# A change to a kernel

A Trainium2 kernel in raw Bass. Each change is traced through the code before it is run; then its result is given, and at the end why.

## The inputs

The reference program's inputs, by name, type and shape:

~~~text
x: float32 [32, 64, 128, 128]
L0_conv_W_Q: float32 [8, 64, 8]
L0_conv_W_K: float32 [8, 64, 8]
L0_conv_W_V: float32 [8, 64, 8]
L0_conv_W_O: float32 [64, 64]
L0_conv_ffn1_w: float32 [64, 64]
L0_conv_ffn1_b: float32 [64]
L0_conv_ffn2_w: float32 [64, 64]
L0_conv_ffn2_b: float32 [64]
L0_conv_g1: float32 [64]
L0_conv_b1: float32 [64]
L0_conv_g2: float32 [64]
L0_conv_b2: float32 [64]
L1_conv_norm1_g: float32 [64]
L1_conv_norm1_b: float32 [64]
L1_conv_fgn_l1_w: float32 [32, 128]
L1_conv_fgn_dw_w: float32 [32, 1, 3, 3]
L1_conv_fgn_gc_w: float32 [32, 32]
L1_conv_fgn_gc_b: float32 [32]
L1_conv_fgn_head_w: float32 [1152, 32]
L1_conv_fgn_head_b: float32 [1152]
L1_conv_norm2_g: float32 [64]
L1_conv_norm2_b: float32 [64]
L1_conv_ffn1_w: float32 [128, 64]
L1_conv_ffn_dw_w: float32 [128, 1, 3, 3]
L1_conv_se1_w: float32 [32, 128]
L1_conv_se1_b: float32 [32]
L1_conv_se2_w: float32 [128, 32]
L1_conv_se2_b: float32 [128]
L1_conv_ffn2_w: float32 [64, 128]
L1_conv_ffn2_b: float32 [64]
~~~

## The kernel

This version passes the check below. Parts that the changes do not touch are left out, as marked.

~~~python
from contextlib import ExitStack
import concourse.bass as bass
from concourse import mybir
F32 = mybir.dt.float32
F32R = mybir.dt.float32r
ALU = mybir.AluOpType
ACT = mybir.ActivationFunctionType
X = mybir.AxisListType.X
P = 128
C = 64
H = W = 128
KX = W // 2 + 1
KG = 33
NH, HD = 8, 8
RPC = 4
CH = RPC * W
NCH = (H // 2) // RPC
NY = 32
FG = 32
NQ = 4
QY = H // NQ
KR = 5
NK = KX // KR
FN = KR * QY
T9 = 9
PI = 3.1415925025939941
HALF_PI = 1.5707963267948966
TINY = 1e-30
SET_LN_EXP = 6
SET_SIGMOID = 2
HEAD_W1H2, HEAD_B1, HEAD_B2, HEAD_W1H1, HEAD_W2H1 = 0, FG, FG + 1, 2 * FG, 3 * FG
HEAD_GROUPS = (HEAD_W1H2, HEAD_W1H1, HEAD_W2H1)
VECS = ["g1", "b1", "f1b", "f2b", "g2", "b2", "n1g", "n1b", "n2g", "n2b", "ob", "gcb", "se2b",
        "se1b", "gate_mul", "gate_add", "minus_b2", "eps", "half_pi", "three", "tiny_mag", "tiny", "se2b3", "f2c"]
NLOADED = VECS.index("eps")
def build(nc, x, vec, tabs, wqkv, wo, f1t, f2, l1t, dwt, gct, head, head_b, w1t, d9, se1t, se2t, w2t, ones, out):
    n_img = x.shape[0]
    ctx = ExitStack()
    with ctx:
        def sb(name, n, parts=P, dtype=F32):
            return ctx.enter_context(nc.sbuf_tensor(name, [parts, n], dtype))
        def sem(name):
            return ctx.enter_context(nc.semaphore(name))
        TB = sb("tables", 3 * P + 130 + 3 * 256 + P)
        o = [0]
        def tab(n):
            o[0] += n
            return TB[:, o[0] - n:o[0]]
        IDN, CEN, ONE = tab(P), tab(P), tab(P)
        DFTW = tab(130)
        DRE, DIM = tab(256), tab(256)
        ICS = tab(256)
        IFW = tab(P)
        V = sb("vectors", len(VECS))
        WQ = sb("w_qkv", 3 * 2 * C)
        WO = sb("w_o", P)
        W1 = sb("w_ffn1", P)
        W2 = sb("w_ffn2", P)
        LW = sb("w_local", NQ * P)
        DW = sb("w_dw", T9)
        GC = sb("w_gate", P)
        HW = sb("w_head", T9 * P)
        NEGI = sb("neg_identity", P, dtype=F32R)
        CW1 = sb("w_conv1", T9 * P, dtype=F32R)
        CW2 = sb("w_conv2", T9 * P, dtype=F32R)
        PR = sb("parts", T9 * P + 2 * FN + 4 * FN, dtype=F32R)
        SE1 = sb("w_se1", FG)
        SE2 = sb("w_se2", P, FG)
        WF = sb("w_out", 2 * P)
        SM = sb("small", 64)
        XC = sb("x_chan", NCH * CH)
        AR = sb("arena", 35844)
        PS = ctx.enter_context(nc.psum_tensor("ps", [P, 8, 512], F32))
        def vec_of(name, parts=P):
            i = VECS.index(name)
            return V[0:parts, i:i + 1]
        def area(off, n):
            return AR[:, off:off + n]
        XP1 = area(0, 8192)
        o[0] = 8192
        def part(n):
            o[0] += n
            return area(o[0] - n, n)
        PROD = part(RPC * 2 * 512)
        PV = [part(RPC * 2 * 512) for _ in range(2)]
        QS = [part(RPC * 384) for _ in range(2)]
        XN = [part(CH) for _ in range(4)]
        SC, EX, PB, OS, Y0, Y1 = (part(CH) for _ in range(6))
        SQ = [part(CH) for _ in range(3)]
        RS = [part(CH) for _ in range(3)]
        XH = [part(CH) for _ in range(3)]
        XT = part(CH)
        MX, SU, RI = part(C), part(C), part(C)
        AF = area(8192, 2 * KG * P)
        RE, IM, MG, TT = (area(16640 + i * KG * H, KG * H) for i in range(4))
        MPW = H + 2
        MP = area(0, (KX + 2) * MPW)
        LPW = QY + 2
        LP = area(8710, (KX + 2) * LPW)
        AC, UU = area(31200, KX * QY), area(13068, KX * QY)
        LOC = area(16640, NQ * KX * QY)
        HWG = PR[:, 0:T9 * P]
        MXF = [PR[:, T9 * P + i * FN:T9 * P + (i + 1) * FN] for i in range(2)]
        LOCP = [PR[:, T9 * P + (2 + i) * FN:T9 * P + (3 + i) * FN] for i in range(4)]
        FMP = area(24960, KX * H)
        PD = [area(8710 + i * T9 * FN, T9 * FN) for i in range(4)]
        EE = [area(14470, T9 * FN), area(33280, T9 * FN)]
        DEN = [area(15910 + i * FN, FN) for i in range(2)]
        RDN = [area(34720 + i * FN, FN) for i in range(4)]
        LSUM, GMUL = SM[:, 40:45], SM[:, 45:46]
        FM2, FP2 = area(0, KG * H), area(4224, KG * H)
        SN, CO = area(8448, KG * H), area(12672, KG * H)
        ZA, ZB = area(16896, C * P), area(25088, C * P)
        BF = area(0, C * P)
        XPW = W + 2
        XP = area(0, (H + 2) * XPW)
        HID = area(16900, H * W)
        o[0] = 33284
        SQE = part(CH)
        RSE = SQE
        XNE = [part(CH) for _ in range(2)]
        XW = [PR[:, i * 6 * XPW:(i + 1) * 6 * XPW] for i in range(2)]
        UE = [part(CH) for _ in range(2)]
        OB = [area(i * CH, CH) for i in range(2)]
        WS = area(2 * CH, 2 * P)
        SUMH = SM[:, 8:8 + NY]
# ... lines 127 to 129 left out
        WN = area((2 * T9 + 1) * P, P)
# ... lines 131 to 168 left out
        s_scores = sem("s_scores")
        s_score_max = sem("s_score_max")
        s_exp_sum = sem("s_exp_sum")
        s_exp_sum_inv = sem("s_exp_sum_inv")
        s_probs = sem("s_probs")
        s_dft_w_made = sem("s_dft_w_made")
        s_dft_h_copied = sem("s_dft_h_copied")
        s_dft_h_made = sem("s_dft_h_made")
        s_mag_squared = sem("s_mag_squared")
        s_re_im_squares = sem("s_re_im_squares")
        s_mag_ln = sem("s_mag_ln")
        s_mag = sem("s_mag")
        s_im_abs = sem("s_im_abs")
        s_phase_den_ln = sem("s_phase_den_ln")
        s_im_factor = sem("s_im_factor")
        s_phase_den = sem("s_phase_den")
        s_mag_done = sem("s_mag_done")
        s_half_tan = sem("s_half_tan")
        s_half_angle = sem("s_half_angle")
        s_phase_den_inv = sem("s_phase_den_inv")
        s_im_sign = sem("s_im_sign")
        s_borders_zeroed = sem("s_borders_zeroed")
        s_phase_done = sem("s_phase_done")
        s_spectrum_padded = sem("s_spectrum_padded")
# ... lines 193 to 251 left out
        s_vec_constants = sem("s_vec_constants")
# ... lines 253 to 259 left out
        def bank(b, n=512, off=0):
            return PS[:, b, off:off + n]
        lay3 = lambda a, n: a.rearrange("p (a b) -> p a b", b=n)
        def later(n, least=1):
            return not isinstance(n, int) or n >= least
        SUM_FIRST, SUM_THEN = (0, 1), (2, 3)
        QKV_BANK = (2, 3, 0, 2)
# ... lines 267 to 302 left out
            def sum_values(rows):
                pvv = PV[u % 2].rearrange("p (m r c) -> p r m c", r=RPC, m=NH)
                for r in rows:
                    for m in range(NH // 2):
                        i = pe.matmul(bank(4, W, r * W), pvv[:, r, m], IDN, start=(r == 0 and m == 0),
                                      stop=(r == RPC - 1 and m == NH // 2 - 1), skip_group_check=True)
                return i
# ... lines 310 to 343 left out
        def rstd(act, im, k, src, dst, var, last_read, ln, done):
            act.wait_ge(var, im * NCH + k + 1)
            if later(k):
                act.wait_ge(last_read, im * NCH + k)
            act.activation(dst, src, ACT.Ln, bias=vec_of("eps")).then_inc(ln, 1)
            act.wait_ge(ln, im * NCH + k + 1)
            act.activation(dst, dst, ACT.Exp, scale=-0.5).then_inc(done, 1)
        def a_act(act, im, k, u, live):
# ... lines 352 to 379 left out
            def take_qkv(rows):
                qsv = QS[u % 2].rearrange("p (j r c) -> p r j c", j=3, r=RPC)
                for r in rows:
                    act.wait_ge(s_qkv_made, im * (NCH * RPC) + RPC * k + r + 1)
                    act.activation(qsv[:, r], bank(QKV_BANK[r], 384).rearrange("p (j c) -> p j c", j=3),
                                   ACT.Copy).then_inc(s_qkv_copied, 1)
# ... lines 386 to 399 left out
            if ff:
                act.wait_ge(s_centred3, im * NCH + k - 2)
                act.activation(SQ[2], bank(7), ACT.Square).then_inc(s_square3, 1)
            if at:
                act.wait_ge(s_attn_projected, im * NCH + k - 1)
                act.activation(Y0, bank(5), ACT.Relu).then_inc(s_attn_relu, 1)
        def a_dve(dve, im, k, u, live):
            qk, sm, _, ff, nm, _ = live
            if sm:
# ... lines 409 to 411 left out
                if later(kk):
                    dve.wait_ge(s_score_exp, im * NCH + kk)
                dve.tensor_reduce(SC, lay3(PROD, HD), X, ALU.add).then_inc(s_scores, 1)
            if qk:
                dve.wait_ge(s_rstd1, im * NCH + k + 1)
                if later(k):
                    dve.wait_ge(s_normed1, im * NCH + k)
                dve.scalar_tensor_tensor(out=XH[0], in0=bank(0), scalar=vec_of("g1"), in1=RS[0],
                                         op0=ALU.mult, op1=ALU.mult).then_inc(s_scaled1, 1)
            if sm:
                kk = k - 1
                dve.wait_ge(s_scores, im * NCH + kk + 1)
                dve.tensor_reduce(MX, sc, X, ALU.max).then_inc(s_score_max, 1)
                dve.wait_ge(s_score_max, im * NCH + kk + 1)
                dve.tensor_tensor(sc, sc, MX.unsqueeze(2).broadcast_to([P, C, NH]), ALU.subtract).then_inc(s_scores_shifted, 1)
            if nm:
                kk = k - 4
# ... lines 429 to 431 left out
                dve.scalar_tensor_tensor(out=XH[2], in0=bank(7), scalar=vec_of("n1g"), in1=RS[2],
                                         op0=ALU.mult, op1=ALU.mult).then_inc(s_scaled3, 1)
            if sm:
                kk = k - 1
                ex = lay3(EX, NH)
                dve.wait_ge(s_score_exp, im * NCH + kk + 1)
                dve.tensor_reduce(SU, ex, X, ALU.add).then_inc(s_exp_sum, 1)
                dve.wait_ge(s_exp_sum, im * NCH + kk + 1)
                dve.reciprocal(RI, SU).then_inc(s_exp_sum_inv, 1)
                dve.wait_ge(s_exp_sum_inv, im * NCH + kk + 1)
                if later(kk):
                    dve.wait_ge(s_pv_products, im * NCH + kk)
                dve.tensor_tensor(lay3(PB, NH), ex, RI.unsqueeze(2).broadcast_to([P, C, NH]), ALU.mult).then_inc(s_probs, 1)
            if ff:
                kk = k - 3
# ... lines 447 to 449 left out
                dve.scalar_tensor_tensor(out=XH[1], in0=bank(6), scalar=vec_of("f2c"), in1=RS[1],
                                         op0=ALU.add, op1=ALU.mult).then_inc(s_scaled2, 1)
                dve.wait_ge(s_scaled2, im * NCH + kk + 1)
                dve.scalar_tensor_tensor(out=XH[1], in0=XH[1], scalar=vec_of("g2"), in1=XC[:, bass.ds(kk * CH, CH)],
                                         op0=ALU.mult, op1=ALU.add).then_inc(s_residual_added, 1)
            if qk:
                q = QS[u % 2].rearrange("p (j g n d) -> p j g n d", j=3, g=2 * RPC, n=NH)
# ... lines 457 to 461 left out
                dve.tensor_tensor(pr, q[:, 0].unsqueeze(3).broadcast_to(shape),
                                  q[:, 1].unsqueeze(2).broadcast_to(shape), ALU.mult).then_inc(s_qk_products, 1)
        def a_pool(pool, im, k, u, live):
            if live[1]:
                kk = k - 1
                pool.wait_ge(s_probs, im * NCH + kk + 1)
                if later(kk, 2):
                    pool.wait_ge(s_attn_summed, im * NCH + kk - 1)
                v = QS[(u - 1) % 2].rearrange("p (j r s m d) -> p j r s m d", j=3, r=RPC, s=2, m=NH)[:, 2]
                pb = PB.rearrange("p (r s n m) -> p r s n m", r=RPC, s=2, n=NH)
# ... lines 472 to 477 left out
                i.then_inc(s_pv_products, 1)
                pool.wait_ge(s_pv_products, im * NCH + kk + 1)
                n = NH // 2 * CH
                pool.tensor_tensor(tile_[:, 0:n], tile_[:, 0:n], tile_[:, n:2 * n], ALU.add).then_inc(s_pv_halved, 1)
        def pipeline(eng, stage, im):
            live = lambda k: tuple(0 <= k - j < NCH for j in range(6))
            for k in range(8):
                stage(eng, im, k, k % 4, live(k))
            with eng.Fori(2, NCH // 4) as k4:
                for u in range(4):
                    stage(eng, im, k4 * 4 + u, u, (True,) * 6)
            for k in range(NCH, NCH + 5):
                stage(eng, im, k, k % 4, live(k))
        B1 = [(i, min(3, C - i)) for i in range(0, C, 3)]
        B2 = [(i, min(4, KG - i)) for i in range(0, KG, 4)]
        NB1, NB2 = len(B1), len(B2)
        GP = 3
        NP = NB2 // GP
        PIECES = [(B2[GP * p][0], sum(n for _, n in B2[GP * p:GP * p + GP])) for p in range(NP)]
        af = AF.rearrange("p (r k m) -> p r k m", r=2, k=KG)
        afc = AF.rearrange("p (r k g c) -> p r k g c", r=2, k=KG, g=2)
        def piece(a, p):
            return a[:, PIECES[p][0] * H:(PIECES[p][0] + PIECES[p][1]) * H]
        def b_pe(pe, im):
            pe.wait_ge(s_pixels_copied, (im + 1) * NCH)
# ... lines 503 to 508 left out
                                  stop=(j == n - 1), skip_group_check=True)
                i.then_inc(s_dft_w_made, 1)
            pe.wait_ge(s_dft_w_copied[0], (im + 1) * (NB1 // 2))
            pe.wait_ge(s_dft_w_copied[1], (im + 1) * (NB1 // 2))
            for g, (k0, n) in enumerate(B2):
                if g >= 4:
                    pe.wait_ge(s_dft_h_copied, im * NB2 + g - 3)
                for j in range(n):
                    a, b = af[:, 0, k0 + j], af[:, 1, k0 + j]
                    for ri in range(2):
                        dst = bank(2 * (g % 4) + ri, H, j * H)
                        pe.matmul(dst, a, DRE[:, ri * H:(ri + 1) * H], start=(j == 0), stop=False,
                                  skip_group_check=True)
                        i = pe.matmul(dst, b, DIM[:, ri * H:(ri + 1) * H], start=False, stop=(j == n - 1),
                                      skip_group_check=True)
                i.then_inc(s_dft_h_made, 1)
        def b1_evac(eng, im, me, copy):
            for g, (c0, n) in enumerate(B1):
                if g % 2 == me:
                    eng.wait_ge(s_dft_w_made, im * NB1 + g + 1)
                    src = bank(g % 4, n * 130).rearrange("p (c r k) -> p r k c", c=n, r=2)
                    for h in range(2):
                        i = copy(afc[:, :, :, h, c0:c0 + n], src[:, :, 32 * h:32 * h + KG])
                    i.then_inc(s_dft_w_copied[me], 1)
        def b_act(act, im):
            b1_evac(act, im, 0, lambda o_, i_: act.activation(o_, i_, ACT.Copy))
            def power(dst, src, p, expo, bias, ready, ln, done):
                act.wait_ge(ready, im * NP + p + 1)
                act.activation(piece(dst, p), piece(src, p), ACT.Ln, bias=vec_of(bias)).then_inc(ln, 1)
                act.wait_ge(ln, im * NP + p + 1)
                act.activation(piece(dst, p), piece(dst, p), ACT.Exp, scale=expo).then_inc(done, 1)
            def magnitude(p):
                power(MG, MG, p, 0.5, "tiny", s_mag_squared, s_mag_ln, s_mag)
            def absolute(p):
                act.wait_ge(s_mag_squared, im * NP + p + 1)
                act.activation(piece(TT, p), piece(IM, p), ACT.Abs).then_inc(s_im_abs, 1)
            def inverse(p):
                power(TT, TT, p, -1.0, "tiny", s_phase_den, s_phase_den_ln, s_phase_den_inv)
            for g, (k0, n) in enumerate(B2):
                act.wait_ge(s_dft_h_made, im * NB2 + g + 1)
                act.activation(RE[:, k0 * H:(k0 + n) * H], bank(2 * (g % 4), n * H), ACT.Copy)
                act.activation(IM[:, k0 * H:(k0 + n) * H], bank(2 * (g % 4) + 1, n * H), ACT.Copy).then_inc(s_dft_h_copied, 1)
                if g % GP == GP - 1:
                    p = g // GP
                    act.wait_ge(s_dft_h_copied, im * NB2 + g + 1)
                    act.activation(piece(MG, p), piece(RE, p), ACT.Square)
                    act.activation(piece(TT, p), piece(IM, p), ACT.Square).then_inc(s_re_im_squares, 1)
                elif g % GP == 0 and g:
                    absolute(g // GP - 1)
                    magnitude(g // GP - 1)
                elif g % GP == 1 and g > 1:
                    inverse(g // GP - 1)
            absolute(NP - 1)
            magnitude(NP - 1)
            inverse(NP - 1)
            for p in range(NP):
                act.wait_ge(s_im_sign, im * NP + p + 1)
                act.activation(piece(IM, p), piece(IM, p), ACT.Copy, scale=-4.0).then_inc(s_im_factor, 1)
            for p in range(NP):
                act.wait_ge(s_phase_den, im * NP + p + 1)
                act.activation(piece(MG, p), piece(MG, p), ACT.Identity, bias=vec_of("tiny_mag")).then_inc(s_mag_done, 1)
                act.wait_ge(s_half_tan, im * NP + p + 1)
                act.activation(piece(RE, p), piece(RE, p), ACT.Arctan).then_inc(s_half_angle, 1)
        def b_dve(dve, im):
            b1_evac(dve, im, 1, lambda o_, i_: dve.tensor_copy(o_, i_))
            def sums(p):
                dve.wait_ge(s_re_im_squares, im * NP + p + 1)
                dve.tensor_tensor(piece(MG, p), piece(MG, p), piece(TT, p), ALU.add).then_inc(s_mag_squared, 1)
            def denominator(p):
                dve.wait_ge(s_im_abs, im * NP + p + 1)
                dve.tensor_scalar(piece(IM, p), piece(IM, p), 0.0, 0.5, ALU.is_ge, ALU.subtract).then_inc(s_im_sign, 1)
                dve.wait_ge(s_mag, im * NP + p + 1)
                dve.tensor_tensor(piece(TT, p), piece(TT, p), piece(MG, p), ALU.add).then_inc(s_phase_den, 1)
            def half_tan(p):
                dve.wait_ge(s_phase_den_inv, im * NP + p + 1)
                dve.scalar_tensor_tensor(out=piece(RE, p), in0=piece(RE, p), scalar=TINY, in1=piece(TT, p),
                                         op0=ALU.add, op1=ALU.mult).then_inc(s_half_tan, 1)
            for p in range(NP):
                sums(p)
                denominator(p)
                half_tan(p)
            dve.wait_ge(s_dft_h_made, (im + 1) * NB2)
            dve.memset(mp[:, 0:KX + 2:KX + 1, :], 0.0).then_inc(s_borders_zeroed, 1)
            dve.memset(mp[:, 1:KX + 1, 0:MPW:MPW - 1], 0.0).then_inc(s_borders_zeroed, 1)
            dve.memset(lp[:, 0:KX + 2:KX + 1, :], 0.0).then_inc(s_borders_zeroed, 1)
            for p in range(NP):
                dve.wait_ge(s_half_angle, im * NP + p + 1)
                dve.wait_ge(s_im_factor, im * NP + p + 1)
                dve.scalar_tensor_tensor(out=piece(RE, p), in0=piece(RE, p), scalar=0.5 * HALF_PI, in1=piece(IM, p),
                                         op0=ALU.subtract, op1=ALU.mult).then_inc(s_phase_done, 1)
        mp = MP.rearrange("p (k y) -> p k y", y=MPW)
        lp = LP.rearrange("p (k y) -> p k y", y=LPW)
        xpv = XP.rearrange("p (r c) -> p r c", c=XPW)
        def b_sync(sp, im):
            sp.wait_ge(s_dft_h_made, (im + 1) * NB2)
            for p, (k0, n) in enumerate(PIECES):
                for lo, src, ready in ((0, MG, s_mag_done), (C, RE, s_phase_done)):
                    sp.wait_ge(ready, im * NP + p + 1)
                    v = lay3(src, H)
                    k1 = max(k0, 1)
                    sp.dma_start(mp[lo:lo + C, 1 + k0:1 + k0 + n, 1:1 + H], v[0:C, k0:k0 + n]).then_inc(s_spectrum_padded, 16)
                    sp.dma_start(mp[lo:lo + C, 33 + k1:33 + k0 + n, 1:1 + H], v[C:P, k1:k0 + n]).then_inc(s_spectrum_padded, 16)
        C1R = 13
        NC1 = KX // C1R
        def c_pe(pe, im):
            pe.wait_ge(s_spectrum_padded, (im + 1) * (64 * NP))
            pe.wait_ge(s_borders_zeroed, (im + 1) * 3)
            for g in range(NC1):
# ... lines 617 to 625 left out
        CUT = [0] + [C1R * (g + 1) - 1 for g in range(NC1 - 1)] + [KX]
        FIRST = 3
        def cut(a, g):
            return a[:, CUT[g] * QY:CUT[g + 1] * QY]
        def c_act(act, im):
            load_set(act, SET_SIGMOID)
            for g in range(NC1 + 1):
                if g < NC1:
                    act.wait_ge(s_local_made, im * NC1 + g + 1)
                    act.activation(lp[:, 1 + g * C1R:1 + (g + 1) * C1R], lay3(bank(g % 2, C1R * LPW), LPW),
                                   ACT.Copy).then_inc(s_local_copied, 1)
                if g >= 1:
                    act.wait_ge(s_dw_taps, (im * NC1 + g) * T9)
                    act.activation(cut(UU, g - 1), cut(AC, g - 1), ACT.Relu, bias=vec_of("three")).then_inc(s_local_relu3, 1)
            act.wait_ge(s_gate_logit, im + 1)
            act.activation(SM[:, 1:2], bank(2, 1), ACT.Sigmoid, bias=vec_of("gcb"),
                           scale=1.0 / (6 * KX * H)).then_inc(s_gate, 1)
            act.wait_ge(s_gate_factor, im + 1)
            act.activation(HWG, HW[:, :], ACT.Copy, scale=GMUL).then_inc(s_head_part1, 1)
        def c_dve(dve, im):
            dve.wait_ge(s_borders_zeroed, (im + 1) * 3)
            a3 = lay3(AC, QY)
            def swish(g):
                dve.wait_ge(s_local_relu3, im * NC1 + g + 1)
                dve.scalar_tensor_tensor(out=cut(AC, g), in0=cut(UU, g), scalar=6.0, in1=cut(AC, g), op0=ALU.min,
                                         op1=ALU.mult, accum_out=LSUM[:, g:g + 1]).then_inc(s_local_swish, 1)
            for g in range(NC1):
                dve.wait_ge(s_local_copied, im * NC1 + g + 1)
                k0, k1 = CUT[g], CUT[g + 1]
                for t in range(T9):
                    src = lp[:, k0 + t % 3:k1 + t % 3, t // 3:t // 3 + QY]
                    w = DW[:, t:t + 1]
                    if t == 0:
                        dve.tensor_scalar(a3[:, k0:k1], src, w, None, ALU.mult).then_inc(s_dw_taps, 1)
                    else:
                        dve.wait_ge(s_dw_taps, (im * NC1 + g) * T9 + t)
                        dve.scalar_tensor_tensor(out=a3[:, k0:k1], in0=src, scalar=w, in1=a3[:, k0:k1], op0=ALU.mult,
                                                 op1=ALU.add).then_inc(s_dw_taps, 1)
                if g >= 1:
                    swish(g - 1)
            swish(NC1 - 1)
            dve.wait_ge(s_local_swish, (im + 1) * NC1)
            dve.tensor_reduce(SM[:, 0:1], LSUM, X, ALU.add).then_inc(s_local_sum, 1)
            dve.wait_ge(s_gate, im + 1)
            dve.tensor_scalar(GMUL, SM[:, 1:2], vec_of("gate_mul"), vec_of("gate_add"), ALU.mult,
                              ALU.add).then_inc(s_gate_factor, 1)
            dve.wait_ge(s_head_part1, im + 1)
            r = slice(HEAD_W2H1, HEAD_W2H1 + FG)
            dve.scalar_tensor_tensor(out=HWG[r], in0=HW[r, :], scalar=SM[r, 45:46], in1=HWG[r],
                                     op0=ALU.mult, op1=ALU.subtract).then_inc(s_head_gated, 1)
        MOVES = (3 * NQ * 16 + 16, 3 * NQ * 16)
        def c_sync(sp, im):
            loc = LOC.rearrange("p (q k) -> p q k", q=NQ)
            for half, (g0, g1) in enumerate(((0, FIRST), (FIRST, NC1))):
                sp.wait_ge(s_local_swish, im * NC1 + g1)
                cols = slice(CUT[g0] * QY, CUT[g1] * QY)
                for q in range(NQ):
                    for row in HEAD_GROUPS:
                        sp.dma_start(loc[row:row + FG, q, cols],
                                     AC[q * FG:(q + 1) * FG, cols]).then_inc(s_local_moved[half], 16)
                if half == 0:
                    sp.dma_start(LOC[HEAD_B1:HEAD_B2 + 1, :], ones).then_inc(s_local_moved[0], 16)
        NF = NQ * NK
        def at(n_g, n_q, lag, full):
            if not full and not 0 <= n_g * NQ + n_q - lag < NF:
                return None
            g, q = n_g + (n_q - lag) // NQ, (n_q - lag) % NQ
            return g, q, g * NQ + q
        def logits(q):
            return PS[:, 3 * (q % 2):3 * (q % 2) + 3, 0:3 * FN].rearrange("p b (t n) -> p b t n", t=3)
        def head_in(g, q):
            return LOC.rearrange("p (q k) -> p q k", q=NQ)[:, q, bass.ds(g * FN, FN)]
# ... lines 698 to 788 left out
        def filter_loop(eng, stage, im):
            for g in range(2):
                for q in range(NQ):
                    stage(eng, im, g, q, False)
            with eng.Fori(2, NK) as g:
                for q in range(NQ):
                    stage(eng, im, g, q, True)
            for q in range(4):
                stage(eng, im, NK, q, False)
        TG = [(0, 1)] + [(k, min(4, 32 - k)) for k in range(1, 32, 4)] + [(32, 1)]
        NT = 2 * len(TG)
        za, zb = (a.rearrange("p (c k) -> p c k", k=P) for a in (ZA, ZB))
        bfc = BF.rearrange("p (h s c) -> p s h c", h=H // 2, s=2)
        def e_sync(sp, im):
            sp.wait_ge(s_filtered, (im + 1) * NF)
            f = lay3(FMP, H)
            for src, dst in ((f[0:C], FM2), (f[C:P], FP2)):
                for g in range(2):
                    sp.dma_start(lay3(dst, H)[g * C:(g + 1) * C], src[:, 32 * g:32 * g + KG]).then_inc(s_filtered_moved, 16)
# ... lines 808 to 841 left out
        def e_zcopy(im, me, eng, n, real, k0, m, emit):
            src = bank(n % 4, m * P).rearrange("p (t g c) -> p g c t", t=m, g=2)
            first = (real and me == 0) or (not real and me == 1)
            off = k0 if first else 64 + k0
            todo = []
            for g in range(2):
                if not first and ((k0 == 0 and g == 0) or (k0 == 32 and g == 1)):
                    continue
                todo.append(((za, zb)[me][:, :, off + 32 * g:off + 32 * g + m], src[:, g]))
            for j, (dst, sr) in enumerate(todo):
                i = emit(dst, sr, real)
            i.then_inc(s_spec_copied[me], 1)
# ... lines 854 to 895 left out
        def e_pool(pool, im):
            pool.wait_ge(s_sin_made, im + 1)
            pool.wait_ge(s_filtered_moved, (im + 1) * 64)
            pool.tensor_tensor(SN, SN, FM2, ALU.mult).then_inc(s_im_made, 1)
        def convs(k):
            if isinstance(k, int):
                first = [(max(2 * k - 7, 0), k - 3)] if 3 <= k <= NCH + 3 else []
                second = [(2 * k - 6, k + 13)] if 4 <= k <= NCH + 2 else []
                return first, second
            return [(k * 2 - 7, k - 3)], [(k * 2 - 6, k + 13)]
        def first_bank(m, u):
            return 0 if isinstance(m, int) and m == 0 else (2 * u - 7) % 4
        def f_pe(pe, im):
            def conv(m, mu, y):
                if later(m, 4):
                    pe.wait_ge(s_hidden_done, im * NY + m - 3)
                pe.wait_ge(s_rows_made, im * NY + m + 1)
                for t in range(T9):
                    src = lay3(XW[mu % 2], XPW)[:, t // 3:t // 3 + 4, t % 3:t % 3 + W]
                    for w in (CW2, CW1):
                        i = pe.matmul(bank(2 + mu % 4), w[:, t * P:(t + 1) * P], src,
                                      start=(t == 0 and w is CW2), stop=(t == T9 - 1 and w is CW1))
                i.then_inc(s_conv_made, 1)
# ... lines 919 to 945 left out
            def project(k, u):
                for h in range(2):
                    i = pe.matmul(bank(u), WS[:, h * P:(h + 1) * P], HID[:, bass.ds(k * CH + h * (H * W // 2), CH)],
                                  start=(h == 0), stop=(h == 1))
                i.then_inc(s_projected, 1)
# ... lines 951 to 957 left out
            def relu3(m, mu):
                act.wait_ge(s_conv_made, im * NY + m + 1)
                if later(m, 2):
                    act.wait_ge(s_hidden_done, im * NY + m - 1)
                act.activation(UE[mu % 2], bank(2 + mu % 4), ACT.Relu, bias=vec_of("three")).then_inc(s_conv_relu3, 1)
            def part1(m, mu, y):
                if later(m, 2):
                    act.wait_ge(s_conv_made, im * NY + m - 1)
                act.activation(lay3(XW[mu % 2], XPW), xpv[:, bass.ds(y * 4, 6), :], ACT.Copy).then_inc(s_rows_part1, 1)
            def moved(k, u, rnd):
                r = rnd - 1 if u < 1 else rnd
                act.wait_ge(s_rows_moved[(u - 1) % 4], (im * (NCH // 4) + r + 1) * 64)
# ... lines 970 to 1008 left out
        def f_dve(dve, im):
            def swish(m, mu, y):
                dve.wait_ge(s_conv_relu3, im * NY + m + 1)
                dve.scalar_tensor_tensor(out=HID[:, bass.ds(y * CH, CH)], in0=UE[mu % 2], scalar=6.0,
                                         in1=bank(2 + mu % 4), op0=ALU.min, op1=ALU.mult,
                                         accum_out=SM[:, bass.ds(m + 8, 1)]).then_inc(s_hidden_done, 1)
            def part2(m, mu, y):
                hi = slice(C, P)
                dve.wait_ge(s_rows_part1, im * NY + m + 1)
                rows = lay3(XW[mu % 2], XPW)[hi]
                dve.tensor_tensor(rows, xpv[hi, bass.ds(y * 4, 6), :], rows, ALU.subtract).then_inc(s_rows_made, 1)
# ... lines 1020 to 1051 left out
            def add_out(k, u, j=0):
                dve.wait_ge(s_projected, im * NCH + k + 1)
                if not isinstance(k, int):
                    dve.wait_ge(s_written[u], (im * (NCH // 2) + j) * 32)
                dve.scalar_tensor_tensor(out=OB[u], in0=bank(u), scalar=vec_of("ob"),
                                         in1=XC[:, bass.ds(k * CH, CH)], op0=ALU.add, op1=ALU.add).then_inc(s_out_ready, 1)
            add_out(0, 0)
            add_out(1, 1)
# ... lines 1060 to 1073 left out
            def store(k, u):
                sp.wait_ge(s_out_ready, im * NCH + k + 1)
                for h in range(2):
                    sp.dma_start(xo[bass.ds(im, 1), h, :, bass.ds(k * CH, CH)].squeeze(0),
                                 OB[u][h * C:(h + 1) * C]).then_inc(s_written[u], 16)
# ... lines 1079 to 1090 left out
        def x_load(sp, im, j):
            for h in range(2):
                sp.dma_start(XC[h * C:(h + 1) * C, bass.ds(j * 2 * CH, 2 * CH)],
                             xi[bass.ds(im, 1), h, :, bass.ds(j * 2 * CH, 2 * CH)].squeeze(0)).then_inc(s_x_loaded, 16)
        def load_set(act, n):
            tables[0] += 1
            act.add_instruction(mybir.InstLoadActFuncSet(
                name=f"I-{900000 + tables[0]}", act_func_set_id=n, engine=mybir.EngineType.Activation,
                ins=[], outs=[]))
# ... lines 1100 to 1124 left out
        N_W = len(list(weight_loads())) * 16
        block = ctx.enter_context(nc.Block())
        @block.sync
        def _(sp):
            sp.wait_ge(s_weights_zeroed, 8)
            for dst, src in weight_loads():
                sp.dma_start(dst, src).then_inc(s_weights_loaded, 16)
            sp.wait_ge(s_weights_made, 9)
            with sp.Fori(0, NCH // 2) as j:
                x_load(sp, 0, j)
            def image(im, more):
                b_sync(sp, im)
                c_sync(sp, im)
                e_sync(sp, im)
                f_sync(sp, im, more)
            if n_img > 1:
                with sp.Fori(0, n_img - 1) as im:
                    image(im, True)
            image(n_img - 1, False)
            for u in range(2):
                sp.wait_ge(s_written[u], n_img * NCH * 16)
        @block.gpsimd
        def _(pool):
            for t in (WQ, WO, W1, LW, WF, HW, GC):
                pool.memset(t[:, :], 0.0).then_inc(s_weights_zeroed, 1)
            pool.memset(WN, 0.0).then_inc(s_weights_zeroed, 1)
            for i, v in enumerate((1e-5, HALF_PI, 3.0, 1e-8, TINY)):
                pool.memset(V[:, NLOADED + i:NLOADED + i + 1], v).then_inc(s_vec_constants, 1)
            with pool.Fori(0, n_img) as im:
                pipeline(pool, a_pool, im)
                filter_loop(pool, d_pool, im)
                e_pool(pool, im)
        @block.tensor
        def _(pe):
            pe.wait_ge(s_weights_loaded, N_W)
            pe.matmul(bank(0, P), WN, CEN, start=True, stop=True)
            pe.matmul(bank(0, 1, P), CEN, vec_of("f2b"), start=True, stop=True).then_inc(s_ffn2_folded, 1)
            pe.wait_ge(s_weights_made, 9)
            with pe.Fori(0, n_img) as im:
                pipeline(pe, a_pe, im)
                b_pe(pe, im)
                c_pe(pe, im)
                pe.wait_ge(s_head_gated, im + 1)
                filter_loop(pe, d_pe, im)
                e_pe(pe, im)
                f_pe(pe, im)
        @block.scalar
        def _(act):
            act.wait_ge(s_weights_loaded, N_W)
            act.wait_ge(s_vec_constants, 5)
            act.wait_ge(s_weights_made, 9)
            with act.Fori(0, n_img) as im:
                load_set(act, SET_LN_EXP)
                pipeline(act, a_act, im)
                b_act(act, im)
                c_act(act, im)
                load_set(act, SET_LN_EXP)
                act.wait_ge(s_local_moved[0], (im + 1) * MOVES[0])
                filter_loop(act, d_act, im)
                e_act(act, im)
                load_set(act, SET_LN_EXP)
                f_act(act, im)
        @block.vector
        def _(dve):
            dve.wait_ge(s_weights_loaded, N_W)
            dve.wait_ge(s_vec_constants, 5)
            taps = lambda a: a.rearrange("p (t k) -> p t k", t=T9)
            dve.tensor_tensor(taps(W9), W1D.unsqueeze(1).broadcast_to([P, T9, P]), taps(D9), ALU.mult).then_inc(s_weights_made, 1)
            dve.wait_ge(s_weights_made, 1)
            dve.tensor_copy(CW1[:, :], W9).then_inc(s_weights_made, 1)
            dve.wait_ge(s_weights_made, 2)
            dve.tensor_tensor(CW2[:, :], W9, CW1[:, :], ALU.subtract).then_inc(s_weights_made, 1)
            dve.tensor_scalar(vec_of("se2b3"), vec_of("se2b"), 3.0, None, ALU.add).then_inc(s_weights_made, 1)
            dve.tensor_scalar(NEGI[:, :], IDN, -1.0, None, ALU.mult).then_inc(s_weights_made, 1)
            r = slice(HEAD_B1, HEAD_B1 + FG)
            dve.tensor_copy(PR[r, 0:T9 * P], HW[r, :]).then_inc(s_weights_made, 1)
            dve.wait_ge(s_weights_made, 5 + 1)
            dve.scalar_tensor_tensor(out=HW[r, :], in0=PR[r, 0:T9 * P], scalar=vec_of("minus_b2")[r], in1=HW[r, :],
                                     op0=ALU.mult, op1=ALU.add).then_inc(s_weights_made, 1)
            dve.wait_ge(s_ffn2_folded, 1)
            dve.tensor_copy(W2[:, :], bank(0, P)).then_inc(s_weights_made, 1)
            dve.tensor_copy(vec_of("f2c"), bank(0, 1, P)).then_inc(s_weights_made, 1)
            with dve.Fori(0, n_img) as im:
                pipeline(dve, a_dve, im)
                b_dve(dve, im)
                c_dve(dve, im)
                dve.wait_ge(s_local_moved[0], (im + 1) * MOVES[0])
                filter_loop(dve, d_dve, im)
                e_dve(dve, im)
                f_dve(dve, im)
# ... lines 1215 to 1219 left out
    def trig(a, b, f):
        m = np.outer(a, b) % P
        t = f(2 * np.pi * np.arange(P) / P)
        t[np.abs(t) < 1e-12] = 0
        return t[m]
    cw, sw = trig(n, k, np.cos), trig(n, k, np.sin)
    ch, sh = trig(n, n, np.cos), trig(n, n, np.sin)
    mult = np.where((k == 0) | (k == KX - 1), 1.0, 2.0)[:, None]
# ... lines 1228 to 1230 left out
def kernel(**inputs):
# ... lines 1232 to 1237 left out
    twice = lambda v: np.tile(v, 2)
    def head_rows(v):
        rows = np.zeros(P, v.dtype)
        for row in HEAD_GROUPS:
            rows[row:row + FG] = v
        return rows
    bias_rows = np.zeros(P, np.float32)
    bias_rows[[HEAD_B1, HEAD_B2]] = 1
    minus_b2 = np.zeros(P, np.float32)
    minus_b2[HEAD_B2] = -1
    vec = np.stack([twice(l0("g1")), twice(l0("b1")), twice(l0("ffn1_b")), twice(l0("ffn2_b")), twice(l0("g2")),
                    twice(l0("b2")), twice(l1("norm1_g")), twice(l1("norm1_b")), twice(l1("norm2_g")),
                    twice(l1("norm2_b")), twice(l1("ffn2_b")), head_rows(l1("fgn_gc_b")), l1("se2_b"),
                    np.tile(l1("se1_b"), NQ), head_rows(np.full(FG, 1 / 6, np.float32)), bias_rows, minus_b2], 1)
# ... lines 1252 to 1273 left out
    args = [nc.dram_tensor(k, v.shape, mybir.dt.from_np(v.dtype), kind="ExternalInput").ap() for k, v in arrays.items()]
    out = nc.dram_tensor("out_dram", a["x"].shape, F32, kind="ExternalOutput").ap()
# ... lines 1276 to 1279 left out
~~~

## The check

Each version is built for the chip and then run in the instruction-level simulator with its race detector on. The run must end, and the outputs must be finite and agree with the reference within bounds. A version can fail by a data race, a semaphore race, a deadlock, NaN or inf, wrong values, a read of memory that it has not written, or a refusal by the build. The simulator fills memory that was never written with NaN and refuses most reads of bytes that still belong to an earlier tile. The race detector takes semaphore waits and drains, with what follows from them, as order. Queue order serves between TensorE's matmuls and transposes, except in the row-tile case below; on another engine it does not order a compute instruction's write after an earlier compute instruction's read, whatever the distance. It also counts as data races, when nothing orders them, two engines on one PSUM bank and 32-partition quadrant, reads included; two matmuls from different row tiles of one tiling mode into one bank and quadrant; and two Pool instructions in which different Q7 cores both read or both write the same 16 partitions, the cores being counted from each operand's start partition. A wait on an engine's compute instruction covers its earlier compute instructions. Most reads of SBUF or PSUM bytes last written under another tensor's name are refused, padding included.

## Change 1, to the kernel above

~~~diff
--- before.py
+++ after.py
@@ -31,7 +31,7 @@
 HEAD_W1H2, HEAD_B1, HEAD_B2, HEAD_W1H1, HEAD_W2H1 = 0, FG, FG + 1, 2 * FG, 3 * FG
 HEAD_GROUPS = (HEAD_W1H2, HEAD_W1H1, HEAD_W2H1)
 VECS = ["g1", "b1", "f1b", "f2b", "g2", "b2", "n1g", "n1b", "n2g", "n2b", "ob", "gcb", "se2b",
-        "se1b", "gate_mul", "gate_add", "minus_b2", "eps", "half_pi", "three", "tiny_mag", "tiny", "se2b3", "f2c"]
+        "se1b", "gate_mul", "gate_add", "minus_b2", "eps", "half_pi", "three", "tiny_mag", "tiny", "minus4", "se2b3", "f2c"]
 NLOADED = VECS.index("eps")
 def build(nc, x, vec, tabs, wqkv, wo, f1t, f2, l1t, dwt, gct, head, head_b, w1t, d9, se1t, se2t, w2t, ones, out):
     n_img = x.shape[0]
@@ -172,10 +172,12 @@
         s_exp_sum_inv = sem("s_exp_sum_inv")
         s_probs = sem("s_probs")
         s_dft_w_made = sem("s_dft_w_made")
-        s_dft_h_copied = sem("s_dft_h_copied")
         s_dft_h_made = sem("s_dft_h_made")
         s_mag_squared = sem("s_mag_squared")
-        s_re_im_squares = sem("s_re_im_squares")
+        s_re_copied = sem("s_re_copied")
+        s_im_copied = sem("s_im_copied")
+        s_re_square = sem("s_re_square")
+        s_im_square = sem("s_im_square")
         s_mag_ln = sem("s_mag_ln")
         s_mag = sem("s_mag")
         s_im_abs = sem("s_im_abs")
@@ -491,9 +493,9 @@
         B1 = [(i, min(3, C - i)) for i in range(0, C, 3)]
         B2 = [(i, min(4, KG - i)) for i in range(0, KG, 4)]
         NB1, NB2 = len(B1), len(B2)
-        GP = 3
-        NP = NB2 // GP
-        PIECES = [(B2[GP * p][0], sum(n for _, n in B2[GP * p:GP * p + GP])) for p in range(NP)]
+        ENDS = (NB2 // 2, NB2 - 2, NB2)
+        NP = len(ENDS)
+        PIECES = [(B2[a][0], sum(n for _, n in B2[a:b])) for a, b in zip((0,) + ENDS, ENDS)]
         af = AF.rearrange("p (r k m) -> p r k m", r=2, k=KG)
         afc = AF.rearrange("p (r k g c) -> p r k g c", r=2, k=KG, g=2)
         def piece(a, p):
@@ -512,7 +514,8 @@
             pe.wait_ge(s_dft_w_copied[1], (im + 1) * (NB1 // 2))
             for g, (k0, n) in enumerate(B2):
                 if g >= 4:
-                    pe.wait_ge(s_dft_h_copied, im * NB2 + g - 3)
+                    pe.wait_ge(s_re_copied, im * NB2 + g - 3)
+                    pe.wait_ge(s_im_copied, im * NB2 + g - 3)
                 for j in range(n):
                     a, b = af[:, 0, k0 + j], af[:, 1, k0 + j]
                     for ri in range(2):
@@ -544,35 +547,41 @@
                 act.activation(piece(TT, p), piece(IM, p), ACT.Abs).then_inc(s_im_abs, 1)
             def inverse(p):
                 power(TT, TT, p, -1.0, "tiny", s_phase_den, s_phase_den_ln, s_phase_den_inv)
+            def re_square(p):
+                act.wait_ge(s_re_copied, im * NB2 + ENDS[p])
+                act.activation(piece(MG, p), piece(RE, p), ACT.Square).then_inc(s_re_square, 1)
             for g, (k0, n) in enumerate(B2):
                 act.wait_ge(s_dft_h_made, im * NB2 + g + 1)
-                act.activation(RE[:, k0 * H:(k0 + n) * H], bank(2 * (g % 4), n * H), ACT.Copy)
-                act.activation(IM[:, k0 * H:(k0 + n) * H], bank(2 * (g % 4) + 1, n * H), ACT.Copy).then_inc(s_dft_h_copied, 1)
-                if g % GP == GP - 1:
-                    p = g // GP
-                    act.wait_ge(s_dft_h_copied, im * NB2 + g + 1)
-                    act.activation(piece(MG, p), piece(RE, p), ACT.Square)
-                    act.activation(piece(TT, p), piece(IM, p), ACT.Square).then_inc(s_re_im_squares, 1)
-                elif g % GP == 0 and g:
-                    absolute(g // GP - 1)
-                    magnitude(g // GP - 1)
-                elif g % GP == 1 and g > 1:
-                    inverse(g // GP - 1)
-            absolute(NP - 1)
-            magnitude(NP - 1)
-            inverse(NP - 1)
+                act.activation(RE[:, k0 * H:(k0 + n) * H], bank(2 * (g % 4), n * H), ACT.Copy).then_inc(s_re_copied, 1)
+                if g == ENDS[0] - 1:
+                    re_square(0)
+                elif g == ENDS[0]:
+                    absolute(0)
+                    magnitude(0)
+                elif g == ENDS[1] - 1:
+                    inverse(0)
+                    re_square(1)
+                elif g == ENDS[1]:
+                    absolute(1)
+                    magnitude(1)
+            re_square(2)
+            act.wait_ge(s_im_copied, (im + 1) * NB2)
+            act.activation(piece(TT, 2), piece(IM, 2), ACT.Square).then_inc(s_im_square, 1)
+            absolute(2)
+            magnitude(2)
+            inverse(1)
+            inverse(2)
+            act.activation(piece(MG, 2), piece(MG, 2), ACT.Identity, bias=vec_of("tiny_mag")).then_inc(s_mag_done, 1)
+            act.wait_ge(s_im_sign, (im + 1) * NP)
+            act.activation(piece(IM, 2), piece(IM, 2), ACT.Copy, scale=-4.0).then_inc(s_im_factor, 1)
             for p in range(NP):
-                act.wait_ge(s_im_sign, im * NP + p + 1)
-                act.activation(piece(IM, p), piece(IM, p), ACT.Copy, scale=-4.0).then_inc(s_im_factor, 1)
-            for p in range(NP):
-                act.wait_ge(s_phase_den, im * NP + p + 1)
-                act.activation(piece(MG, p), piece(MG, p), ACT.Identity, bias=vec_of("tiny_mag")).then_inc(s_mag_done, 1)
                 act.wait_ge(s_half_tan, im * NP + p + 1)
                 act.activation(piece(RE, p), piece(RE, p), ACT.Arctan).then_inc(s_half_angle, 1)
         def b_dve(dve, im):
             b1_evac(dve, im, 1, lambda o_, i_: dve.tensor_copy(o_, i_))
             def sums(p):
-                dve.wait_ge(s_re_im_squares, im * NP + p + 1)
+                dve.wait_ge(s_re_square, im * NP + p + 1)
+                dve.wait_ge(s_im_square, im * NP + p + 1)
                 dve.tensor_tensor(piece(MG, p), piece(MG, p), piece(TT, p), ALU.add).then_inc(s_mag_squared, 1)
             def denominator(p):
                 dve.wait_ge(s_im_abs, im * NP + p + 1)
@@ -583,10 +592,21 @@
                 dve.wait_ge(s_phase_den_inv, im * NP + p + 1)
                 dve.scalar_tensor_tensor(out=piece(RE, p), in0=piece(RE, p), scalar=TINY, in1=piece(TT, p),
                                          op0=ALU.add, op1=ALU.mult).then_inc(s_half_tan, 1)
-            for p in range(NP):
-                sums(p)
-                denominator(p)
-                half_tan(p)
+            for g, (k0, n) in enumerate(B2):
+                dve.wait_ge(s_dft_h_made, im * NB2 + g + 1)
+                dve.tensor_copy(IM[:, k0 * H:(k0 + n) * H], bank(2 * (g % 4) + 1, n * H)).then_inc(s_im_copied, 1)
+                if g == ENDS[0]:
+                    sums(0)
+                elif g == ENDS[1] - 1:
+                    denominator(0)
+                elif g == ENDS[1]:
+                    half_tan(0)
+                    sums(1)
+            sums(2)
+            denominator(1)
+            denominator(2)
+            half_tan(1)
+            half_tan(2)
             dve.wait_ge(s_dft_h_made, (im + 1) * NB2)
             dve.memset(mp[:, 0:KX + 2:KX + 1, :], 0.0).then_inc(s_borders_zeroed, 1)
             dve.memset(mp[:, 1:KX + 1, 0:MPW:MPW - 1], 0.0).then_inc(s_borders_zeroed, 1)
@@ -596,13 +616,21 @@
                 dve.wait_ge(s_im_factor, im * NP + p + 1)
                 dve.scalar_tensor_tensor(out=piece(RE, p), in0=piece(RE, p), scalar=0.5 * HALF_PI, in1=piece(IM, p),
                                          op0=ALU.subtract, op1=ALU.mult).then_inc(s_phase_done, 1)
+        def b_pool(pool, im):
+            whole = lambda name, p: vec_of(name).broadcast_to([P, PIECES[p][1] * H])
+            for p in range(NP - 1):
+                pool.wait_ge(s_im_copied, im * NB2 + ENDS[p])
+                pool.tensor_tensor(piece(TT, p), piece(IM, p), piece(IM, p), ALU.mult).then_inc(s_im_square, 1)
+                pool.wait_ge(s_phase_den, im * NP + p + 1)
+                pool.tensor_tensor(piece(MG, p), piece(MG, p), whole("tiny_mag", p), ALU.add).then_inc(s_mag_done, 1)
+                pool.tensor_tensor(piece(IM, p), piece(IM, p), whole("minus4", p), ALU.mult).then_inc(s_im_factor, 1)
         mp = MP.rearrange("p (k y) -> p k y", y=MPW)
         lp = LP.rearrange("p (k y) -> p k y", y=LPW)
         xpv = XP.rearrange("p (r c) -> p r c", c=XPW)
         def b_sync(sp, im):
             sp.wait_ge(s_dft_h_made, (im + 1) * NB2)
-            for p, (k0, n) in enumerate(PIECES):
-                for lo, src, ready in ((0, MG, s_mag_done), (C, RE, s_phase_done)):
+            for lo, src, ready in ((0, MG, s_mag_done), (C, RE, s_phase_done)):
+                for p, (k0, n) in enumerate(PIECES):
                     sp.wait_ge(ready, im * NP + p + 1)
                     v = lay3(src, H)
                     k1 = max(k0, 1)
@@ -1148,10 +1176,11 @@
             for t in (WQ, WO, W1, LW, WF, HW, GC):
                 pool.memset(t[:, :], 0.0).then_inc(s_weights_zeroed, 1)
             pool.memset(WN, 0.0).then_inc(s_weights_zeroed, 1)
-            for i, v in enumerate((1e-5, HALF_PI, 3.0, 1e-8, TINY)):
+            for i, v in enumerate((1e-5, HALF_PI, 3.0, 1e-8, TINY, -4.0)):
                 pool.memset(V[:, NLOADED + i:NLOADED + i + 1], v).then_inc(s_vec_constants, 1)
             with pool.Fori(0, n_img) as im:
                 pipeline(pool, a_pool, im)
+                b_pool(pool, im)
                 filter_loop(pool, d_pool, im)
                 e_pool(pool, im)
         @block.tensor
@@ -1171,7 +1200,7 @@
         @block.scalar
         def _(act):
             act.wait_ge(s_weights_loaded, N_W)
-            act.wait_ge(s_vec_constants, 5)
+            act.wait_ge(s_vec_constants, 6)
             act.wait_ge(s_weights_made, 9)
             with act.Fori(0, n_img) as im:
                 load_set(act, SET_LN_EXP)
@@ -1187,7 +1216,7 @@
         @block.vector
         def _(dve):
             dve.wait_ge(s_weights_loaded, N_W)
-            dve.wait_ge(s_vec_constants, 5)
+            dve.wait_ge(s_vec_constants, 6)
             taps = lambda a: a.rearrange("p (t k) -> p t k", t=T9)
             dve.tensor_tensor(taps(W9), W1D.unsqueeze(1).broadcast_to([P, T9, P]), taps(D9), ALU.mult).then_inc(s_weights_made, 1)
             dve.wait_ge(s_weights_made, 1)
~~~

### Trace

1. The diff, hunk by hunk.
 - `VECS` gains "minus4" after "tiny"; `V` grows by one column.
 - `s_dft_h_copied` and `s_re_im_squares` go; `s_re_copied`, `s_im_copied`, `s_re_square`, `s_im_square` come.
 - `GP` is replaced by `ENDS`, so `PIECES` changes.
 - `b_pe` waits on both copy semaphores.
 - `b_act` copies only RE, squares RE, squares IM only for piece 2, and finishes MG and IM only for piece 2.
 - `b_dve` copies IM from PSUM, with sums, denominators and half_tans interleaved.
 - `b_pool` is new: TT=IM², MG+tiny and IM·(-4) for pieces 0 and 1.
 - `b_sync` sends all MG pieces, then all RE pieces.
 - Pool memsets a sixth constant and calls `b_pool`; the constant waits become 6.

2. Constants. "eps" stays at index 17, so `NLOADED` is 17. The six values fill eps, half_pi, three, tiny_mag, tiny, minus4 in that order. Six increments meet waits of 6. Pool reads `V` after `s_im_copied`, which DVE increments after its own wait for 6, so Pool's own memsets are ordered before those reads.

3. Pieces. B2 has nine groups: eight of 4 and one of 1. `ENDS` = (4, 7, 9) and `PIECES` = (0,16), (16,12), (28,5), 33 in all. `NP` stays 3, so `s_spectrum_padded` still receives 3·2·2·16 = 192 = 64·NP per image. DMA lower rows use k1 = 1 for piece 0, as before.

4. PSUM. Group g uses banks 2(g%4) for RE and 2(g%4)+1 for IM. ACT reads the even bank and DVE the odd one, so they never share a bank. For g=4 PE rewrites banks 0 and 1 after `s_re_copied >= 1` and `s_im_copied >= 1`; for g=8 it needs 5 and 5. Both readers are covered. `c_pe` comes after `s_spectrum_padded`, which follows from all of the copies.

5. Does the new writer of IM (20864 to 25087) or TT (29312 to 33535) meet a phase A reader? DVE's first IM copy waits `s_dft_h_made`, and PE issues group 0 only after both `s_dft_w_copied` counts and `s_pixels_copied`, which puts ACT's and DVE's phase A work before it. Pool's TT write follows its own phase A work and `s_im_copied`. The full phase A wait list is partly unprinted, but no printed line shows a gap.

6. Can it deadlock?
 - g=0..3: ACT and DVE copy; ACT does re_square(0); Pool sees `s_im_copied` 4 and gives `s_im_square` 1.
 - g=4: DVE copies, then sums(0) needs re_square 1 and im_square 1, giving mag_squared 1. ACT does absolute(0) and magnitude(0).
 - g=6: DVE copies, then denominator(0) needs im_abs 1 and mag 1, giving phase_den 1. ACT inverse(0) uses it, then does re_square(1).
 - g=7: DVE does half_tan(0) and sums(1). The latter needs im_square 2, from Pool after phase_den 1 and im_copied 7. ACT absolute(1) follows mag_squared 2.
 - After g=8: ACT does re_square(2), waits im_copied 9 and makes im_square 3; DVE's sums(2), denominator(1) and denominator(2) follow; then come ACT's inverse(1), inverse(2) and DVE's half_tans. No cycle appears.

7. Data order within a piece. Pool's IM² read ends before sums(p), through `s_im_square`. ACT's Abs over TT follows `s_mag_squared`. DVE rewrites IM after `s_im_abs`. Pool touches MG and IM after `s_phase_den`; that DVE instruction follows the one for `s_im_sign`, and a wait covers earlier instructions. So Pool's arithmetic on its own pieces is ordered against earlier accesses. All Pool operands start at partition 0, hence the same cores serve the same partitions. They are all in SBUF, as Pool requires.

8. Semaphores now have two incrementing engines. `s_im_square`: Pool for p=0 and 1, ACT for p=2. Can ACT's arrive before Pool's second? ACT has already passed `s_mag_squared >= 2` in absolute(1); DVE made that after `s_im_square >= 2`. At that point only Pool had incremented, so both Pool counts are in. This closes.

9. `s_mag_done`: Pool for p=0 and 1, ACT for p=2 by
 `act.activation(piece(MG, 2), piece(MG, 2), ACT.Identity, bias=vec_of("tiny_mag")).then_inc(s_mag_done, 1)`.
 What puts ACT's increment after Pool's second? Before it ACT has waited for im_square's predecessors through mag_squared, and `s_phase_den >= 3`. The im_square 2 increment comes from Pool's third-last instruction; it covers Pool's MG0 and IM0 work, so Pool's first `s_mag_done` is in. Pool's MG1 add comes after im_square 2, behind `pool.wait_ge(s_phase_den, im * NP + p + 1)` with value 2. phase_den 3 is made by DVE in denominator(2), which waits only `s_im_abs` and `s_mag`, both from ACT. half_tan(1) waits on ACT as well. No printed wait on ACT or DVE between phase_den 2 and ACT's Identity comes from Pool.

10. Consequence in image 0. The count is 1 after Pool's MG0. Either Pool's MG1 or ACT's MG2 can take it to 2. SP's wait for p=1, `sp.wait_ge(ready, im * NP + p + 1)` with value 2, can be met by ACT's increment while Pool has not finished MG1; the DMA would then read `piece(MG, 1)` under Pool's write. In later images the same holds with 3·im added.

11. `s_im_factor` has the same shape. ACT waits `s_im_sign >= 3`, a DVE count, and then increments for piece 2; Pool's IM1 multiply depends only on phase_den 2 and Pool's queue. DVE's last loop at p=1 waits `s_im_factor >= 2`, which ACT's increment can meet, and then reads `piece(IM, 1)`. The other wait there, `s_half_angle`, is from ACT and does not mention Pool.

12. Is a late Pool likely in practice? Pool's MG1 and IM1 operations cover 1536 elements each, while ACT still has work on pieces 2 and 1 before its increments. The timed run may well meet the intended order and give right values. The detector needs an established order, though, and speed is not one.

13. Weighing. Banks, copies, constants and progress close. The two shared counters do not: second Pool increment and ACT increment are unordered, and a wait for 2 lies between. This holds on every schedule, first on `s_mag_done`. The possible read of MG1 under the Pool write is the derived data race, but the ambiguous wait itself is the direct fault. The forecast is a report of a semaphore race.

Verdict before the run: it fails with a semaphore race (chance of passing: 6 in 100).

### Result

The version failed with a semaphore race.

~~~text
SemaphoreRace: Activation (I-4877) increments semaphore 156:s_mag_done from 2 to 3 and is not ordered after SP (I-143)'s wait for it >= 2, which can be met by Pool (I-992) (incremented it to 2) and also by this update: on hardware the wait may pass after either.
~~~

## Trying a fix

Steps 9 and 10 found it: Activation (I-4877) takes s_mag_done from 2 to 3, unordered after SP (I-143)'s wait for 2 and after Pool (I-992). Step 11 names the twin, s_im_factor. ACT must wait for Pool's second count on each.

~~~diff
--- before.py
+++ after.py
@@ -572,6 +572,8 @@
             inverse(1)
             inverse(2)
+            act.wait_ge(s_mag_done, im * NP + NP - 1)
             act.activation(piece(MG, 2), piece(MG, 2), ACT.Identity, bias=vec_of("tiny_mag")).then_inc(s_mag_done, 1)
             act.wait_ge(s_im_sign, (im + 1) * NP)
+            act.wait_ge(s_im_factor, im * NP + NP - 1)
             act.activation(piece(IM, 2), piece(IM, 2), ACT.Copy, scale=-4.0).then_inc(s_im_factor, 1)
             for p in range(NP):
~~~

Each ACT increment now follows Pool's two, so a wait for 2 can be met only by Pool. The new waits could deadlock, but Pool needs only s_phase_den 2, which DVE makes from ACT work issued earlier, sums(2) included. The counts are 3·im + 2. s_im_square is already ordered through s_mag_squared. What remains is a fault hidden in left-out lines, which weighs little. Chance of passing: 88 in 100.

The patched version passed the check.

The run confirms that the two waits cure the fault; the message calls for the wait on `s_mag_done`, while no run shows the wait on `s_im_factor` to be needed, and the patched version was not run on a chip. They add more order than the data need: ACT's piece 2 work and the arctangents behind it now wait for Pool's piece 1, so that overlap is given up. "Pool needs only s_phase_den 2" is false: `b_pool` also waits for `s_im_copied` 7, which DVE gives earlier.

## Why change 1 failed

The rule that decides is that a later increment is safe when it is ordered after the wait, or after the increments that the wait counted. It comes from how the detector judges a wait for at least a count; the check itself only names a semaphore race as a failure. Before the change ACT alone raised `s_mag_done` and `s_im_factor`, in piece order.

A chip could be harmed (not run). The architecture page of the Trainium skill says engines synchronize only through semaphores. An early ACT count would let SP move MG piece 1 before Pool's add. On `s_im_factor` it would let DVE read IM piece 1 before Pool's multiply by -4.

The trace in hindsight. Step 9 decided it, and step 10 named the wait in the message; both hold. The recount agrees: `NP` 3, pieces of 16, 12 and 5 rows, 192 DMA counts, 1536 elements in piece 1. Step 12's view that the timed run may meet the intended order was a guess; the first run's order of counts bears it out for `s_mag_done`. Step 5 rested partly on left-out phase A lines, and the patched version, which leaves them alone and passes, supports it. Step 11's `s_im_factor` was mended in the same patch, so no run showed it as a fault by itself. Step 8's closing of `s_im_square` holds: the patched version leaves that counter shared and passes.

To carry over. When a change divides the pieces of one stage between engines but keeps one counting semaphore, check for each intermediate wait that the other engine's increment is ordered after that wait, or after the increments that the wait counts. Otherwise add a wait that gives this order, or give each engine its own semaphore and recount the per-image multiplier.
